# A change to a kernel

A Trainium2 kernel in Tile for eight cores. Each change is traced through the code before it is run; then its result is given, and at the end why.

## The inputs

From the reference program:

~~~python
kernel_name = 'mk_adaln_attn_ffn_d1_seqx_r8_cedd83'
~~~

The reference program's inputs, by name, type and shape, before any split over the cores:

~~~text
x: bfloat16 [32, 128, 128]
cond_1024: bfloat16 [32, 128]
L0_cond_W: bfloat16 [128, 256]
L0_cond_b: bfloat16 [128]
L0_cond_alpha: bfloat16 [128]
L0_attn_Wq: bfloat16 [128, 128]
L0_attn_bq: bfloat16 [128]
L0_attn_Wk: bfloat16 [128, 128]
L0_attn_bk: bfloat16 [128]
L0_attn_Wv: bfloat16 [128, 128]
L0_attn_bv: bfloat16 [128]
L0_attn_Wo: bfloat16 [128, 128]
L0_attn_bo: bfloat16 [128]
L0_attn_rel_k_emb: bfloat16 [257, 8]
L0_attn_rel_v_emb: bfloat16 [257, 8]
L0_cond2_Wx: bfloat16 [128, 128]
L0_cond2_Wh: bfloat16 [128, 128]
L0_cond2_b: bfloat16 [128]
L0_ffn_router_w: bfloat16 [8, 128]
L0_ffn_expert_w1: bfloat16 [8, 512, 128]
L0_ffn_expert_b1: bfloat16 [8, 512]
L0_ffn_expert_w2: bfloat16 [8, 128, 512]
L0_ffn_expert_b2: bfloat16 [8, 128]
~~~

## The kernel

This version passes the check below.

~~~python
import concourse.bass as bass
from concourse import mybir
AF = mybir.ActivationFunctionType
ALU = mybir.AluOpType
AX = mybir.AxisListType
BF = mybir.dt.bfloat16
F32 = mybir.dt.float32
U32 = mybir.dt.uint32
K1 = 7
BURN = 18
ALL8 = [list(range(8))]
def input_shard_spec():
    s = ("core_a", "core_b", "hbm")
    return {"x": (s, None, None), "cond_1024": (s, None)}
def kernel(tc, ins, outs):
    with tc.tile_pool(name="cst", bufs=1) as cst, tc.tile_pool(
        name="ps", bufs=1, space=bass.MemoryType.PSUM
    ) as psp, tc.manual_schedule():
        _kernel(tc, ins, outs, cst, psp)
def _kernel(tc, ins, outs, cst, psp):
    nc = tc.nc
    out = outs[0]
    NB = 4
    MM = nc.tensor.matmul
    V, A, G, S = nc.vector, nc.scalar, nc.gpsimd, nc.sync
    def mm(o, lhsT, rhs, start=False, stop=False):
        MM(o, lhsT=lhsT, rhs=rhs, start=start, stop=stop, skip_group_check=True)
    bank = [psp.tile([128, 512], F32, name=f"bank{i}") for i in range(8)]
    def C(shape, dt=BF, name=None):
        return cst.tile(shape, dt, name=name)
    x, cond = ins["x"], ins["cond_1024"]
    vA = C([128, 128], name="vA")
    V.memset(vA[:], 0.0)
    vB = C([128, 128], name="vB")
    V.memset(vB[:], 0.0)
    vC = C([128, 128], name="vC")
    V.memset(vC[:], 0.0)
    xn = C([128, 4, 128], name="xn")
    S.dma_start(out=xn[:], in_=x[:, :, :].rearrange("b t d -> t b d"))
    Wn = C([128, 256], name="Wn")
    A.dma_start(out=Wn[:], in_=ins["L0_cond_W"][:, :])
    S.dma_start(out=vA[0:4, :], in_=cond[:, :])
    A.dma_start(out=vA[5:6, :], in_=ins["L0_cond_b"][:].unsqueeze(0))
    S.dma_start(out=vA[4:5, :], in_=ins["L0_cond_alpha"][:].unsqueeze(0))
    dum = C([128, 2], F32, name="dum")
    V.memset(dum[:], 0.0)
    dum2 = C([128, 2], F32, name="dum2")
    A.activation(out=dum2[:, 0:1], in_=dum[:, 0:1], func=AF.Sigmoid)
    wn = {}
    for v in ["Wq", "Wk", "Wv", "Wo"]:
        wn[v] = C([128, 128], name=v + "n")
        S.dma_start(out=wn[v][:], in_=ins["L0_attn_" + v][:, :])
    for i, v in enumerate(["attn_bq", "attn_bk", "attn_bv", "attn_bo", "cond2_b"]):
        S.dma_start(out=vB[i : i + 1, :], in_=ins["L0_" + v][:].unsqueeze(0))
    tabk = C([128, 2, 8], name="tabk")
    rk = ins["L0_attn_rel_k_emb"]
    S.dma_start(out=tabk[:], in_=rk[0:256, :].rearrange("(a p) d -> p a d", a=2))
    rvr = C([128, 1024], name="rvr")
    rv = ins["L0_attn_rel_v_emb"][:, :]
    S.dma_start(out=rvr[:], in_=bass.AP(rv.tensor, 8, [[8, 128], [1, 1024]]))
    Wx = C([128, 128], name="Wx")
    S.dma_start(out=Wx[:], in_=ins["L0_cond2_Wx"][:, :])
    w1T = C([128, 1, 4096], name="w1T")
    S.dma_start_transpose(out=w1T[:], in_=ins["L0_ffn_expert_w1"][:, :, :].flatten_outer_dims())
    w2T = C([128, 4, 1024], name="w2T")
    S.dma_start_transpose(out=w2T[:], in_=ins["L0_ffn_expert_w2"][:, :, :].flatten_outer_dims())
    Wh2 = C([128, 128], name="Wh2")
    S.dma_start(out=Wh2[:], in_=ins["L0_cond2_Wh"][:, :])
    S.dma_start(out=vC[8:16, :], in_=ins["L0_ffn_router_w"][:, :])
    S.dma_start(out=vC[16:24, :], in_=ins["L0_ffn_expert_b2"][:, :])
    S.dma_start(out=vC[32:64, :], in_=ins["L0_ffn_expert_b1"][:, :].flatten().rearrange("(a m) -> a m", m=128))
    xtok = C([128, 4, 128], name="xtok")
    S.dma_start(out=xtok[:], in_=x[:, :, :].flatten().rearrange("(p i c) -> p i c", p=128, i=4))
    def sel(t, base, pat, cm, op=ALU.not_equal, fill=1.0):
        G.affine_select(out=t, in_=t, compare_op=op, fill=fill, base=base, pattern=pat, channel_multiplier=cm)
    ident = C([128, 128], name="ident")
    G.memset(ident[:], 0.0)
    sel(ident[:], 0, [[-1, 128]], 1)
    nident = C([128, 128], name="nident")
    G.memset(nident[:], 0.0)
    sel(nident[:], 0, [[-1, 128]], 1, fill=-1.0)
    def rowsel(r, n):
        return ident[:, r : r + 1].to_broadcast([128, n])
    Hb = [C([128, 4, 129], name=f"H{j}") for j in range(2)]
    Hbuf = [[Hb[j][:, b, :] for j in range(2)] for b in range(NB)]
    aA = C([128, 4, 128], name="aA")
    aB = C([128, 4, 128], name="aB")
    Q2 = C([128, 4, 8, 2, 128], name="Q2")
    Q2f = Q2[:].rearrange("d i R j q -> d (i R j q)")
    V.memset(aA[:, :, 0:1], 0.0)
    V.memset(aB[:, :, 0:1], 0.0)
    V.memset(Hb[0][:], 0.0)
    V.memset(Q2f[:, 0:2048], 0.0)
    tabz = C([128, 2, 128], name="tabz")
    RV = C([128, 64, 17], name="RV")
    vaug = C([128, 4, 16, 9], name="vaug")
    w2n = C([128, 8, 64, 2], name="w2n")
    I2 = C([128, 64], name="I2")
    WqP = [C([128, 2, 128], name=f"WqP{i}") for i in range(2)]
    mask = C([128, 16], F32, name="mask")
    J = C([128, 128], name="J")
    gate = C([128, 4, 128], name="gateb")
    iot = C([128, 8], F32, name="iot")
    G.memset(Q2f[:, 2048:5120], 0.0)
    G.memset(J[:], 0.0)
    sel(J[:], -127, [[1, 128]], 1)
    G.memset(tabz[:], 0.0)
    G.memset(Q2f[:, 5120:8192], 0.0)
    for i in range(2):
        G.memset(WqP[i][:], 0.0)
    G.memset(mask[:], 1.0)
    sel(mask[:], 0, [[-8, 16]], 1, ALU.is_ge, 0.0)
    sel(mask[:], 7, [[8, 16]], -1, ALU.is_ge, 0.0)
    G.memset(RV[:, :, 16:17], 1.0)
    G.memset(I2[:], 0.0)
    sel(I2[:], 0, [[-1, 64]], 1)
    sel(I2[:], -64, [[-1, 64]], 1)
    G.memset(vaug[:, :, :, 8:9], 1.0)
    G.memset(w2n[:], 0.0)
    xT = [C([128, 128], name=f"xT{b}") for b in range(NB)]
    WT = C([128, 256], name="WT")
    hcol = C([128, 4], name="hcol")
    alf = C([128, 1], F32, name="alf")
    leak = C([128, 2], F32, name="leak")
    for b in range(NB):
        mm(bank[b][:, 0:128], xn[:, b, :], ident[:], start=True, stop=True)
    for i in range(2):
        mm(bank[4][:, i * 128 : (i + 1) * 128], Wn[:, i * 128 : (i + 1) * 128], ident[:], start=(i == 0))
    mm(bank[5][:, 0:128], vA[:], ident[:], start=True)
    for b in range(NB):
        (V.tensor_copy if b % 2 == 0 else A.copy)(out=xT[b][:], in_=bank[b][:, 0:128])
    A.copy(out=WT[:], in_=bank[4][:, 0:256])
    V.tensor_copy(out=Hb[0][:, :, 0], in_=bank[5][:, 0:4])
    V.tensor_copy(out=alf[:], in_=bank[5][:, 4:5])
    V.tensor_copy(out=Hb[1][:, :, 0], in_=bank[5][:, 0:4])
    WhT, WzT = WT[:, 0:128], WT[:, 128:256]
    V.tensor_scalar(out=leak[:, 0:1], in0=alf[:], scalar1=-1.0, scalar2=1.0, op0=ALU.mult, op1=ALU.add)
    V.tensor_scalar(out=leak[:, 1:2], in0=alf[:], scalar1=-1.0, scalar2=None, op0=ALU.add)
    dleak = C([128, 128], name="dleak")
    V.tensor_scalar(out=dleak[:], in0=ident[:], scalar1=leak[:, 0:1], scalar2=None, op0=ALU.mult)
    ndleak = C([128, 128], name="ndleak")
    V.tensor_scalar(out=ndleak[:], in0=nident[:], scalar1=leak[:, 0:1], scalar2=None, op0=ALU.mult)
    V.tensor_copy(out=hcol[:], in_=bank[5][:, 0:4])
    nalpha = C([128, 128], name="nalpha")
    hs = C([128, 512], name="hs")
    zb = [C([128, 128], name=f"zb{b}") for b in range(NB)]
    rot = {}
    def R(tag, n=2, shape=(128, 128), dt=BF):
        l = rot.setdefault(tag, [[], 0])
        if len(l[0]) < n:
            l[0].append(C(list(shape), dt, name=f"{tag}_{len(l[0])}"))
            l[1] += 1
            return l[0][-1]
        t = l[0][l[1] % n]
        l[1] += 1
        return t
    ops = []
    LAT = {"PE": 200, "A": 150, "V": 125, "G": 140}
    def op(eng, dur, fn, deps=(), prio=0.0, release=0.0):
        ops.append([eng, dur, fn, [d for d in deps if d is not None], prio, release, None])
        return ops[-1]
    hprev = [None] * NB
    aup = [None] * NB
    bankdone = {}
    for k in range(K1 + 1):
        for b in range(NB):
            pr = k * 2000 + b * 500
            p = bank[(4 * k + b) % 6]
            H, Hn = Hbuf[b][k % 2], Hbuf[b][(k + 1) % 2]
            st = {}
            last = k == K1
            fine = k >= K1 - 1
            def pre(p=p, b=b, k=k, fine=fine):
                if k == 0 or fine:
                    mm(p[:, 0:128], WzT, xT[b][:], start=True)
                    mm(p[:, 0:128], vA[:], rowsel(5, 128))
                else:
                    mm(p[:, 0:128], ident[:], zb[b][:], start=True)
            def main(p=p, H=H, k=k, fine=fine):
                if k == 0:
                    mm(p[:, 0:1], WhT, H[:, 0:1], stop=True)
                    mm(p[:, 128:129], dleak[:], H[:, 0:1])
                    return
                mm(p[:, (0 if fine else 1) : 128], WhT, H[:, (0 if fine else 1) : 128], stop=True)
                if fine:
                    mm(p[:, 128:256], ident[:], H[:, 0:128])
                    mm(p[:, 128:256], nalpha[:], H[:, 0:128])
                else:
                    mm(p[:, 128:256], dleak[:], H[:, 0:128])
                if 0 < k < 3:
                    mm(p[:, 257:384], ndleak[:], H[:, 1:128])
            def sig(p=p, b=b, st=st):
                st["g"] = R(f"g{b}")
                A.activation(out=st["g"][:], in_=p[:, 0:128], func=AF.Sigmoid)
            def zbc(p=p, b=b):
                A.copy(out=zb[b][:], in_=p[:, 0:128])
            def um(b=b, st=st):
                st["u"] = R(f"u{b}")
                V.tensor_tensor(out=st["u"][:], in0=st["g"][:], in1=xT[b][:], op=ALU.mult)
            def ua(p=p, st=st):
                mm(p[:, 128:256], ident[:], st["u"][:], stop=True)
            def th(p=p, b=b, st=st, last=last):
                if last:
                    A.activation(out=hs[:, b * 128 : (b + 1) * 128], in_=p[:, 128:256], func=AF.Tanh)
                    return
                st["f"] = R(f"f{b}")
                A.activation(out=st["f"][:], in_=p[:, 128:256], func=AF.Tanh)
            def f2(b=b, st=st):
                st["f2"] = R(f"f2{b}")
                A.activation(out=st["f2"][:], in_=st["f"][:], func=AF.Square)
            def am(b=b, st=st, k=k):
                V.tensor_scalar(
                    out=(aB if k == 3 else aA)[:, b, 1:128],
                    in0=st["f2"][:, 1:128],
                    scalar1=leak[:, 1:2],
                    scalar2=leak[:, 0:1],
                    op0=ALU.mult,
                    op1=ALU.add,
                )
            def f2h(b=b, st=st, H=H):
                st["x"] = R(f"aH{b}")
                G.tensor_tensor(out=st["x"][:, 1:128], in0=st["f2"][:, 1:128], in1=H[:, 1:128], op=ALU.mult)
            def cf2(p=p, st=st):
                mm(p[:, 257:384], dleak[:], st["x"][:, 1:128])
            def aH(b=b, st=st, H=H, k=k):
                st["x"] = R(f"aH{b}")
                G.tensor_tensor(out=st["x"][:], in0=(aA if k == 3 else aB)[:, b, :], in1=H[:, 0:128], op=ALU.mult)
            def caH(p=p, st=st):
                mm(p[:, 256:384], nident[:], st["x"][:])
            def cf(p=p, st=st):
                mm(p[:, 256:384], ident[:], st["f"][:], stop=True)
            def sc(p=p, b=b, st=st, Hn=Hn, k=k):
                V.tensor_tensor_scan(
                    out=Hn[:, 1:129],
                    data0=(aA if k <= 3 else aB)[:, b, :],
                    data1=p[:, 256:384] if k > 0 else st["f"][:],
                    initial=0.0,
                    op0=ALU.mult,
                    op1=ALU.add,
                )
            h = hprev[b]
            o_pre = op("PE", 70 if 0 < k and not fine else 140, pre, [bankdone.get((4 * k + b) % 6)], pr - 300)
            o_main = op("PE", 200 if fine else 140, main, [o_pre, h], pr)
            o_sig = op("A", 158, sig, [o_main], pr)
            if k == 0:
                op("A", 158, zbc, [o_main], pr + 1500)
            o_u = op("V", 135, um, [o_sig], pr)
            o_x = None
            if 3 <= k < K1:
                o_aH = op("G", 383, aH, [h, aup[b]], pr)
                o_x = op("PE", 66, caH, [o_aH, o_sig], pr)
            o_ua = op("PE", 66, ua, [o_u, o_main], pr)
            o_th = op("A", 158, th, [o_ua], pr)
            if last:
                continue
            if k <= 3:
                o_f2 = op("A", 200, f2, [o_th], pr + (900 if k == 3 else 0))
                aup[b] = op("V", 223, am, [o_f2], pr + (900 if k == 3 else 0))
                if 0 < k < 3:
                    o_f2h = op("G", 383, f2h, [o_f2], pr)
                    o_x = op("PE", 66, cf2, [o_f2h], pr)
            o_cf = op("PE", 66, cf, [o_th, o_main], pr) if k > 0 else o_th
            hprev[b] = op("V", 316, sc, [o_cf, o_x] + ([aup[b]] if k != 3 else []), pr)
            bankdone[(4 * k + b) % 6] = hprev[b]
    wT3 = C([128, 3, 128], name="wT3")
    WqT, WkT, WvT = (wT3[:, i, :] for i in range(3))
    WoT = C([128, 128], name="WoT")
    vq = [C([128, 128], name=f"vq{i}") for i in range(2)]
    vcol = C([128, 8], name="vcol")
    vcc = C([128, 8], name="vcc")
    b1c = C([128, 32], F32, name="b1c")
    bocol = vcol[:, 3:4]
    rwT = vcc[:]
    Rk = C([128, 256], name="Rk")
    Wc = C([128, 128], name="Wc")
    c0 = C([128, 1], F32, name="c0")
    BG = 1e6
    def bg(eng, dur, fn, deps=(), release=0.0, prio=BG):
        return op(eng, dur, fn, deps, prio, release)
    bg("V", 170, lambda: V.tensor_scalar(out=nalpha[:], in0=nident[:], scalar1=alf[:], scalar2=None, op0=ALU.mult), release=2500)
    o1 = bg(
        "PE", 200,
        lambda: [mm(bank[6][:, i * 128 : (i + 1) * 128], wn[v][:], ident[:], start=(i == 0)) for i, v in enumerate(["Wq", "Wk", "Wv"])],
        release=2500,
    )
    o2 = bg("A", 371, lambda: A.copy(out=wT3[:].rearrange("p a b -> p (a b)"), in_=bank[6][:, 0:384]), [o1])
    def c2_():
        mm(bank[7][:, 0:128], wn["Wo"][:], ident[:], start=True)
        mm(bank[7][:, 128:256], vB[:], ident[:])
        mm(bank[7][:, 256:384], wn["Wo"][:], Wx[:])
    o3 = bg("PE", 200, c2_, release=7500)
    o4 = bg("A", 60, lambda: A.copy(out=vcol[:], in_=bank[7][:, 128:136]), [o3])
    o6 = bg("A", 158, lambda: A.copy(out=WoT[:], in_=bank[7][:, 0:128]), [o3])
    o7 = bg("A", 158, lambda: A.copy(out=Wc[:], in_=bank[7][:, 256:384]), [o3])
    def c0mm():
        mm(bank[7][:, 0:1], Wx[:], bocol, start=True)
        mm(bank[7][:, 0:1], vB[:], ident[:, 4:5], stop=True)
    o8 = bg("PE", 100, c0mm, [o4, o6, o7])
    o9 = bg("A", 60, lambda: A.copy(out=c0[:], in_=bank[7][:, 0:1]), [o8])
    o10 = bg("G", 140, lambda: G.tensor_copy(out=tabz[:, :, 0:8], in_=tabk[:]), release=5500)
    def c3_():
        mm(bank[6][:, 0:128], tabz[:, 1, :], J[:], start=True)
        mm(bank[6][:, 128:256], tabz[:, 0, :], J[:])
    o11 = bg("PE", 140, c3_, [o10, o2])
    o12 = bg("A", 264, lambda: A.copy(out=Rk[:], in_=bank[6][:, 0:256]), [o11])
    d67 = [o12, o9]
    for h in range(2):
        ox = bg(
            "PE", 265, lambda h=h: mm(bank[6 + h][:], J[:], rvr[:, h * 512 : (h + 1) * 512], start=True), [d67[h]], release=7000
        )
        for s_ in range(2):
            d67[h] = bg(
                "A", 264,
                lambda h=h, s=s_: A.copy(
                    out=RV[:, h * 32 + s * 16 : h * 32 + s * 16 + 16, 0:16],
                    in_=bank[6 + h][:, s * 256 : (s + 1) * 256].rearrange("k (n x) -> k n x", x=16),
                ),
                [ox],
            )
    cvq = []
    for hb in range(2):
        src = wT3[:, 0, :].rearrange("k (g y x) -> k g y x", g=4, y=2)[:, :, hb, :]
        for p in range(2):
            bg(
                "G", 176,
                lambda hb=hb, p=p, src=src: G.tensor_copy(
                    out=WqP[hb][:, p, 64 * p : 64 * p + 64].rearrange("k (g x) -> k g x", g=4), in_=src
                ),
                [o2],
            )
        srcb = vB[:].rearrange("k (g y x) -> k g y x", g=4, y=2)[:, :, hb, :]
        cvq.append(
            bg(
                "G", 230,
                lambda hb=hb, srcb=srcb: G.tensor_copy(
                    out=vq[hb][:].rearrange("k (p g x) -> k p g x", p=2, g=4),
                    in_=srcb.unsqueeze(1).to_broadcast([128, 2, 4, 16]),
                ),
                release=7500,
            )
        )
    for hb in range(2):
        bg("PE", 140, lambda hb=hb: mm(bank[6 + hb][:, 0:256], vq[hb][:], rowsel(0, 256), start=True), [cvq[hb], d67[hb]])
    free = {"PE": 0.0, "A": 0.0, "V": 0.0, "G": 3000.0}
    left = list(ops)
    order = []
    while left:
        best = None
        for o in left:
            if any(d[6] is None for d in o[3]):
                continue
            t = max([free[o[0]], o[5]] + [d[6] + d[1] + (20 if d[0] == o[0] else LAT[d[0]]) for d in o[3]])
            key = (t + (o[1] * 0.7 + 150 if o[4] >= BG else 0), o[4])
            if best is None or key < best[0]:
                best = (key, t, o)
        _, t, o = best
        o[6] = t
        free[o[0]] = t + o[1]
        order.append(o)
        left.remove(o)
    order.sort(key=lambda o: o[6])
    cut = max(i for i, o in enumerate(order) if o[0] == "G") + 1
    for o in order[:cut]:
        o[2]()
    with tc.collective(replica_groups=ALL8, shared_outs=[Q2[0:8]], sems=2) as cc:
        for o in order[cut:]:
            o[2]()
        hsv = hs[:].rearrange("k (j p q) -> k p j q", j=2, p=2)
        qx = [C([128, 2, 128], name=f"qx{i}") for i in range(2)]
        for hb in range(2):
            o = bank[6 + hb][:, 0:256].rearrange("m (j q) -> m j q", j=2)
            for p in range(2):
                mm(o, WqP[hb][:, p, :], hsv[:, p])
            V.tensor_copy(out=qx[hb][:].rearrange("m j q -> m (j q)"), in_=bank[6 + hb][:, 0:256])
        for hb in range(2):
            inc = cc.remote_dma_broadcast_einops(
                Q2[0:8, 2 * hb : 2 * hb + 2].rearrange("d i R j q -> d i R (j q)"),
                qx[hb][:].rearrange("m j q -> m (j q)").rearrange_multi_partition("(s d) f -> s d f", d=8),
                remote_sem=cc.sems[hb],
                rearrange="R (S i) d f -> S d i R f",
                sizes={"i": 2},
            )
            cc.wait_inc(cc.sems[hb], inc, acquire=[Q2[0:8, 2 * hb : 2 * hb + 2]])
    mm(bank[1][:], vB[:], rowsel(0, 512), start=True)
    mm(bank[1][:], WqT, hs[:], stop=True)
    mm(bank[0][:], vB[:], rowsel(1, 512), start=True)
    mm(bank[0][:], WkT, hs[:], stop=True)
    mm(bank[2][:], rowsel(2, 128), vB[:].unsqueeze(1).to_broadcast([128, 4, 128]), start=True)
    for b in range(NB):
        mm(bank[2][:, b * 128 : (b + 1) * 128], hs[:, b * 128 : (b + 1) * 128], WvT)
    qsb = C([128, 512], name="qsb")
    A.copy(out=qsb[:], in_=bank[1][:])
    kT = C([128, 512], name="kT")
    A.copy(out=kT[:], in_=bank[0][:])
    A.activation(out=dum2[:, 1:2], in_=dum[:, 0:1], func=AF.Exp)
    Qm = C([128, 16, 512], name="Qm")
    qv = qsb[:].rearrange("p (b q) -> p b q", b=4)
    for lo, hi in ((0, 32), (32, 128)):
        for h in range(16):
            eng = G if h % 5 == 4 else V
            eng.tensor_scalar(
                out=Qm[:, h, :].rearrange("p (b q) -> p b q", b=4)[:, :, lo:hi],
                in0=qv[:, :, lo:hi],
                scalar1=mask[:, h : h + 1],
                scalar2=None,
                op0=ALU.mult,
            )
    V.tensor_copy(out=vaug[:, :, :, 0:8], in_=bank[2][:].rearrange("p (b h d) -> p b h d", b=4, h=16))
    Q4 = Qm[:].rearrange("p h (b q) -> p h b q", b=4)
    Pt = C([128, 128, 64], name="Pt")
    Pf = Pt[:].rearrange("k q n -> k (q n)")
    Q2s = Q2[:].rearrange("d (j p) R t q -> d q j (p R t)", p=2)
    def s2(c):
        sb = bank[3 + c % 5]
        for j in range(8):
            q = c * 8 + j
            mm(
                sb[:, j * 64 : (j + 1) * 64],
                Rk[:, 127 - q : 255 - q],
                Q2s[:, q].rearrange("d j n -> d n j"),
                start=(j == 0),
            )
    def s1(c):
        S5 = bank[3 + c % 5][:].rearrange("k (q p h j) -> k j p q h", q=8, p=2, j=2)
        for b in range(NB):
            mm(
                S5[:, b // 2, b % 2],
                kT[:, b * 128 : (b + 1) * 128],
                Q4[:, :, b, c * 8 : c * 8 + 8].rearrange("p h q -> p q h"),
                stop=(b == 3),
            )
        A.activation(
            out=Pf[:, c * 512 : (c + 1) * 512], in_=bank[3 + c % 5][:], func=AF.Exp, scale=float(1.0 / 8**0.5)
        )
    rden = C([128, 64], F32, name="rden")
    def w2_chunk(c):
        for j in range(4):
            m = 4 * c + j
            i, o = divmod(m, 30)
            mm(
                bank[i][:, o * 17 : o * 17 + 17],
                Pf[:, m * 128 : (m + 1) * 128],
                RV[:, m, :],
                start=(o == 0),
                stop=(o == 29 or m == 63),
            )
            if o == 29 or m == 63:
                n = o + 1
                v = bank[i][:, 0 : n * 17].rearrange("p (m x) -> p m x", x=17)
                sl = slice(30 * i, 30 * i + n)
                V.reciprocal(out=rden[:, sl], in_=v[:, :, 16])
                for par in range(2):
                    rs = slice(64 * par, 64 * par + 64)
                    V.tensor_tensor(
                        out=w2n[rs, :, sl, par],
                        in0=v[rs, :, 8 * par : 8 * par + 8].rearrange("p m d -> p d m"),
                        in1=rden[rs, sl].unsqueeze(1).to_broadcast([64, 8, n]),
                        op=ALU.mult,
                    )
    for c in range(5):
        s2(c)
    for c in range(5):
        s1(c)
    for c in range(16):
        w2_chunk(c)
        if c + 5 < 16:
            s2(c + 5)
            s1(c + 5)
    A.activation(out=dum2[:, 0:1], in_=Pt[:, 127, 0:1], func=AF.Gelu)
    w2r = C([128, 8, 128], name="w2r")
    with tc.collective(replica_groups=ALL8, shared_outs=[w2r[:]], sems=1) as cc:
        inc = cc.remote_dma_broadcast_einops(
            w2r[:].rearrange("p d q -> p (d q)"),
            w2n[:].rearrange("p d m a -> p (d m a)"),
            remote_sem=cc.sems[0],
            rearrange="R (a S z) f -> S (a R z) f",
            sizes={"a": 2, "z": 8},
        )
        cc.wait_inc(cc.sems[0], inc, acquire=[w2r[:]])
    on = C([128, 512], name="on")
    rec = C([128, 64], F32, name="rec")
    pwsb = C([128, 512], name="pwsb")
    I2v = I2[:].rearrange("p (R i j) -> p i R j", i=4, j=2)
    pw = bank[2]
    pwv = pw[:].rearrange("q (i h d) -> q i h d", i=4, d=8)
    oT = C([128, 512], name="oT")
    def w1(b):
        for h in range(16):
            n = ((b % 2) * 16 + h) * 2 + b // 2
            mm(bank[3 + b][:, h * 9 : h * 9 + 9], Pt[:, :, n], vaug[:, b, h, :], start=(h == 0), stop=(h == 15))
        v = bank[3 + b][:, 0:144].rearrange("p (n d) -> p n d", d=9)
        r_ = rec[:, b * 16 : b * 16 + 16]
        V.reciprocal(out=r_, in_=v[:, :, 8])
        V.tensor_tensor(
            out=on[:, b * 128 : (b + 1) * 128].rearrange("p (n d) -> p n d", d=8),
            in0=v[:, :, 0:8],
            in1=r_.unsqueeze(2).to_broadcast([128, 16, 8]),
            op=ALU.mult,
        )
    def w2back():
        for d in range(8):
            mm(pwv[:, :, :, d], w2r[:, d, :], I2v, start=(d == 0), stop=(d == 7))
        A.copy(out=pwsb[:], in_=pw[:])
    BS = BURN
    xphi = [C([128, 128], name=f"xphi{b}") for b in range(NB)]
    xplo = [C([128, 128], name=f"xplo{b}") for b in range(NB)]
    hst = [[C([128, 64], name=f"hst{b}{j}") for j in range(2)] for b in range(NB)]
    NH = BS // 2 + 1
    for b in range(NB):
        for j in range(2):
            G.memset(hst[b][j][:], 0.0)
            G.tensor_copy(out=hst[b][j][:, 0:NH], in_=hcol[:, b : b + 1].to_broadcast([128, NH]))
    tb = [bank[0], bank[1], bank[2], bank[7]]
    def proj1(b):
        sl = slice(b * 128, (b + 1) * 128)
        mm(tb[b][:, 0:128], on[:, sl], ident[:], start=True)
        mm(tb[b][:, 0:128], pwsb[:, sl], ident[:], stop=True)
        V.tensor_copy(out=oT[:, sl], in_=tb[b][:, 0:128])
    def xpart(b):
        mm(bank[3 + b][:, 256:384], Wx[:], xT[b][:], start=True)
    def proj2(b):
        sl = slice(b * 128, (b + 1) * 128)
        xp = bank[3 + b][:, 256:384]
        mm(xp, Wc[:], oT[:, sl], stop=True)
        A.activation(out=xphi[b][:], in_=xp, func=AF.Identity, bias=c0[:])
    def proj3(b):
        V.scalar_tensor_tensor(
            out=xplo[b][:], in0=bank[3 + b][:, 256:384], scalar=c0[:], in1=xphi[b][:], op0=ALU.add, op1=ALU.subtract
        )
    mm(bank[7][:, 0:128], vC[:], ident[:], start=True, stop=True)
    V.tensor_copy(out=vcc[:], in_=bank[7][:, 8:16])
    V.tensor_copy(out=b1c[:], in_=bank[7][:, 32:64])
    w1(0)
    w1(1)
    w2back()
    w1(2)
    xpart(0)
    xpart(1)
    w1(3)
    xpart(2)
    proj1(0)
    proj1(1)
    proj2(0)
    proj1(2)
    proj2(1)
    xpart(3)
    proj1(3)
    proj2(2)
    proj2(3)
    for b in range(NB):
        proj3(b)
    h2b = C([128, 512], name="h2b")
    h2v = h2b[:].rearrange("k (y o b c) -> k b o c y", y=2, o=2, b=4)
    for s in range(BS + 2):
        cl = max(0, (BS - s + 1) // 2)
        t0 = 2 * cl - BS + s
        n = 64 - cl
        for b in range(NB):
            p = bank[2 * b + s % 2]
            xs = slice(t0, t0 + 2 * n - 1, 2)
            mm(p[:, 0:n], ident[:], xphi[b][:, xs], start=True)
            if s >= BS - 2:
                mm(p[:, 0:n], ident[:], xplo[b][:, xs])
            mm(p[:, 0:n], Wh2[:], hst[b][s % 2][:, cl:64], stop=True)
            if s == BS + 1:
                A.activation(out=h2v[:, b, 1], in_=p[:, 0:n].rearrange("k (c y) -> k c y", y=2), func=AF.Tanh)
            else:
                A.activation(out=hst[b][(s + 1) % 2][:, cl:64], in_=p[:, 0:n], func=AF.Tanh)
            if s == BS:
                G.tensor_copy(
                    out=h2v[:, b, 0], in_=hst[b][(s + 1) % 2][:].rearrange("k (c y) -> k c y", y=2)
                )
    hpb = [bank[i] for i in range(4)]
    o2b = [bank[4], bank[5]]
    hid = [None] * 32
    acc = C([128, 512], F32, name="acc")
    gatef = C([128, 4, 8], F32, name="gatef")
    G.memset(gate[:], 0.0)
    G.iota(iot[:], [[1, 8]], base=0, channel_multiplier=0, allow_small_or_imprecise_dtypes=True)
    outb = C([128, 512], name="outb")
    def hp(n):
        p = hpb[n % 4]
        pb = n % 8 == 7
        if pb:
            mm(p[:], vC[:], rowsel(32 + n, 512), start=True)
        mm(p[:], w1T[:, 0, n * 128 : (n + 1) * 128], h2b[:], start=not pb, stop=True)
        hid[n] = R("hd", 6, (128, 512))
        A.activation(out=hid[n][:], in_=p[:], func=AF.Gelu, **({} if pb else {"bias": b1c[:, n : n + 1]}))
    def second(n):
        e, f = divmod(n, 4)
        o2 = o2b[e % 2]
        for i in range(4):
            mm(
                o2[:, i * 128 : (i + 1) * 128],
                hid[n][:, i * 128 : (i + 1) * 128],
                w2T[:, f, e * 128 : (e + 1) * 128],
                start=(f == 0 and i == 0),
                stop=(f == 3),
            )
        if f == 3:
            for i in range(4):
                sl = slice(i * 128, (i + 1) * 128)
                V.scalar_tensor_tensor(
                    out=(outb if e == 7 else acc)[:, sl],
                    in0=o2[:, sl],
                    scalar=gatef[:, i, e : e + 1],
                    in1=acc[:, sl],
                    op0=ALU.mult,
                    op1=ALU.add,
                )
    def router():
        lg = bank[6]
        for i in range(4):
            mm(lg[:, i * 8 : (i + 1) * 8], h2b[:, i * 128 : (i + 1) * 128], rwT, start=(i == 0), stop=(i == 3))
        ls = C([128, 4, 8], F32, name="ls")
        V.tensor_copy(out=ls[:].rearrange("p a b -> p (a b)"), in_=lg[:, 0:32])
        m8 = C([128, 4, 8], F32, name="m8")
        i8 = C([128, 4, 8], U32, name="i8")
        for i in range(4):
            V.max(out=m8[:, i, :], in_=ls[:, i, :])
        for i in range(4):
            V.max_index(out=i8[:, i, :], in_max=m8[:, i, :], in_values=ls[:, i, :])
        dl = C([128, 4, 8], F32, name="dl")
        V.tensor_tensor(out=dl[:], in0=m8[:], in1=m8[:, :, 0:1].to_broadcast([128, 4, 8]), op=ALU.subtract)
        th = C([128, 4, 8], F32, name="th")
        A.activation(out=th[:], in_=dl[:], func=AF.Tanh, scale=0.5)
        i8f = C([128, 4, 8], F32, name="i8f")
        V.tensor_copy(out=i8f[:], in_=i8[:])
        q1 = C([128, 4, 8], F32, name="q1")
        V.tensor_scalar(out=q1[:], in0=th[:], scalar1=-1.0, scalar2=1.0, op0=ALU.mult, op1=ALU.add)
        q2 = C([128, 4, 8], F32, name="q2")
        V.reciprocal(out=q2[:], in_=q1[:])
        ex = C([128, 4, 8], F32, name="ex")
        V.scalar_tensor_tensor(out=ex[:], in0=th[:], scalar=1.0, in1=q2[:], op0=ALU.add, op1=ALU.mult)
        sm = C([128, 4, 2], F32, name="sm")
        V.tensor_reduce(out=sm[:, :, 0], in_=ex[:], axis=AX.X, op=ALU.add)
        V.tensor_reduce(out=sm[:, :, 1], in_=ex[:, :, 0:2], axis=AX.X, op=ALU.add)
        den = C([128, 4], F32, name="den")
        V.scalar_tensor_tensor(out=den[:], in0=sm[:, :, 0], scalar=1e-9, in1=sm[:, :, 1], op0=ALU.mult, op1=ALU.add)
        rd = C([128, 4], F32, name="rd")
        V.reciprocal(out=rd[:], in_=den[:])
        wj = C([128, 4, 2], F32, name="wj")
        V.tensor_tensor(out=wj[:], in0=ex[:, :, 0:2], in1=rd[:].unsqueeze(2).to_broadcast([128, 4, 2]), op=ALU.mult)
        gt = [C([128, 4, 8], F32, name=f"gt{j}") for j in range(4)]
        for j in range(2):
            V.tensor_tensor(
                out=gt[j][:],
                in0=iot[:].unsqueeze(1).to_broadcast([128, 4, 8]),
                in1=i8f[:, :, j : j + 1].to_broadcast([128, 4, 8]),
                op=ALU.is_equal,
            )
        for j in range(2):
            V.tensor_tensor(
                out=gt[2 + j][:], in0=gt[j][:], in1=wj[:, :, j : j + 1].to_broadcast([128, 4, 8]), op=ALU.mult
            )
        V.tensor_tensor(out=gatef[:], in0=gt[2][:], in1=gt[3][:], op=ALU.add)
        V.tensor_copy(out=gate[:, :, 16:24], in_=gatef[:])
    def resid():
        x1p = bank[7]
        oT4 = oT[:].rearrange("p (n i) -> p n i", i=4)
        mm(x1p[:], rowsel(3, 128), vB[:].unsqueeze(1).to_broadcast([128, 4, 128]), start=True)
        for i in range(4):
            mm(x1p[:, i * 128 : (i + 1) * 128], oT4[:, :, i], WoT[:], stop=(i == 3))
        V.tensor_tensor(out=acc[:], in0=xtok[:].rearrange("p i c -> p (i c)"), in1=x1p[:], op=ALU.add)
    def b2add():
        gT = C([128, 512], name="gT")
        for i in range(4):
            mm(bank[6][:, i * 128 : (i + 1) * 128], gate[:, i, :], ident[:], start=(i == 0), stop=(i == 3))
        V.tensor_copy(out=gT[:], in_=bank[6][:])
        for i in range(4):
            mm(
                bank[7][:, i * 128 : (i + 1) * 128],
                gT[:, i * 128 : (i + 1) * 128],
                vC[:],
                start=(i == 0),
                stop=(i == 3),
            )
        V.tensor_tensor(out=acc[:], in0=acc[:], in1=bank[7][:], op=ALU.add)
    hp(0)
    hp(1)
    for n in range(32):
        if n == 0:
            router()
            resid()
        if n + 2 < 32:
            hp(n + 2)
        if n == 3:
            b2add()
        second(n)
    every = C([128, 8, 512], name="every")
    with tc.collective(replica_groups=ALL8, shared_outs=[every[:]], sems=1) as cc:
        inc = cc.remote_dma_broadcast_einops(every[:], outb[:], remote_sem=cc.sems[0], repeat="R p f -> S p R f")
        cc.wait_inc(cc.sems[0], inc, acquire=[every[:]])
    S.dma_start(out=out[:, :, :].flatten().rearrange("(r p f) -> p r f", r=8, p=128), in_=every[:])
~~~

## The check

Each version is built for the chip and then run in the instruction-level simulator with its race detector on. The run must end, and the outputs must be finite and agree with the reference within bounds. A version can fail by a data race, a semaphore race, a deadlock, NaN or inf, wrong values, a read of memory that it has not written, or a refusal by the build. The simulator fills memory that was never written with NaN and refuses most reads of bytes that still belong to an earlier tile. Tile gives a tile its slot at its first write; tiles of one tag take their slots in the order in which the code first writes them, while other ready work may be reordered; a deadlock over slots is found when the kernel is built.

## Change 1, to the kernel above

~~~diff
--- before.py
+++ after.py
@@ -28,6 +28,11 @@
     bank = [psp.tile([128, 512], F32, name=f"bank{i}") for i in range(8)]
     def C(shape, dt=BF, name=None):
         return cst.tile(shape, dt, name=name)
+    wz = C([128, 512], name="wz")
+    nc.vector.memset(wz[:], 0.0)
+    def warm(n, bk=7, w=512):
+        for _ in range(n):
+            mm(bank[bk][:, 0:w], wz[:, 0:128], wz[:, 0:w], start=True, stop=True)
     x, cond = ins["x"], ins["cond_1024"]
     vA = C([128, 128], name="vA")
     V.memset(vA[:], 0.0)
@@ -122,11 +127,13 @@
     hcol = C([128, 4], name="hcol")
     alf = C([128, 1], F32, name="alf")
     leak = C([128, 2], F32, name="leak")
+    warm(5)
     for b in range(NB):
         mm(bank[b][:, 0:128], xn[:, b, :], ident[:], start=True, stop=True)
     for i in range(2):
         mm(bank[4][:, i * 128 : (i + 1) * 128], Wn[:, i * 128 : (i + 1) * 128], ident[:], start=(i == 0))
     mm(bank[5][:, 0:128], vA[:], ident[:], start=True)
+    warm(1)
     for b in range(NB):
         (V.tensor_copy if b % 2 == 0 else A.copy)(out=xT[b][:], in_=bank[b][:, 0:128])
     A.copy(out=WT[:], in_=bank[4][:, 0:256])
@@ -239,8 +246,8 @@
                     op1=ALU.add,
                 )
             h = hprev[b]
-            o_pre = op("PE", 70 if 0 < k and not fine else 140, pre, [bankdone.get((4 * k + b) % 6)], pr - 300)
-            o_main = op("PE", 200 if fine else 140, main, [o_pre, h], pr)
+            o_pre = op("PE", 60 if 0 < k and not fine else 120, pre, [bankdone.get((4 * k + b) % 6)], pr - 300)
+            o_main = op("PE", 180 if fine else 120, main, [o_pre, h], pr)
             o_sig = op("A", 158, sig, [o_main], pr)
             if k == 0:
                 op("A", 158, zbc, [o_main], pr + 1500)
@@ -322,11 +329,12 @@
         src = wT3[:, 0, :].rearrange("k (g y x) -> k g y x", g=4, y=2)[:, :, hb, :]
         for p in range(2):
             bg(
-                "G", 176,
+                "G", 176.5,
                 lambda hb=hb, p=p, src=src: G.tensor_copy(
                     out=WqP[hb][:, p, 64 * p : 64 * p + 64].rearrange("k (g x) -> k g x", g=4), in_=src
                 ),
                 [o2],
+                release=15500,
             )
         srcb = vB[:].rearrange("k (g y x) -> k g y x", g=4, y=2)[:, :, hb, :]
         cvq.append(
@@ -336,7 +344,7 @@
                     out=vq[hb][:].rearrange("k (p g x) -> k p g x", p=2, g=4),
                     in_=srcb.unsqueeze(1).to_broadcast([128, 2, 4, 16]),
                 ),
-                release=7500,
+                release=15500,
             )
         )
     for hb in range(2):
@@ -359,7 +367,7 @@
         order.append(o)
         left.remove(o)
     order.sort(key=lambda o: o[6])
-    cut = max(i for i, o in enumerate(order) if o[0] == "G") + 1
+    cut = max(i for i, o in enumerate(order) if o[0] == "G" and o[4] < BG) + 1
     for o in order[:cut]:
         o[2]()
     with tc.collective(replica_groups=ALL8, shared_outs=[Q2[0:8]], sems=2) as cc:
@@ -662,11 +670,12 @@
         for i in range(4):
             mm(x1p[:, i * 128 : (i + 1) * 128], oT4[:, :, i], WoT[:], stop=(i == 3))
         V.tensor_tensor(out=acc[:], in0=xtok[:].rearrange("p i c -> p (i c)"), in1=x1p[:], op=ALU.add)
-    def b2add():
-        gT = C([128, 512], name="gT")
+    gT = C([128, 512], name="gT")
+    def b2a():
         for i in range(4):
             mm(bank[6][:, i * 128 : (i + 1) * 128], gate[:, i, :], ident[:], start=(i == 0), stop=(i == 3))
         V.tensor_copy(out=gT[:], in_=bank[6][:])
+    def b2b():
         for i in range(4):
             mm(
                 bank[7][:, i * 128 : (i + 1) * 128],
@@ -684,8 +693,10 @@
             resid()
         if n + 2 < 32:
             hp(n + 2)
-        if n == 3:
-            b2add()
+        if n == 9:
+            b2a()
+        if n == 13:
+            b2b()
         second(n)
     every = C([128, 8, 512], name="every")
     with tc.collective(replica_groups=ALL8, shared_outs=[every[:]], sems=1) as cc:
~~~

### Trace

1. Hunks in order.
   - New `wz` tile (128x512 bf16), its VectorE memset, and `warm`, which writes bank 7.
   - `warm(5)` before the first transposes and `warm(1)` after them, on bank 7.
   - Model durations of `o_pre` (70/140 to 60/120) and `o_main` (200/140 to 180/120), which feed the list scheduler that fixes emission order.
   - `WqP` copies: duration 176.5 and release 15500. `vq` copies: release 7500 to 15500.
   - `cut` ignores background G ops.
   - `b2add` is split into `b2a` at n == 9 and `b2b` at n == 13; `gT` is created earlier.

2. `warm`. `wz` is set by `nc.vector.memset(wz[:], 0.0)` before any use. The operands are bf16 SBUF, and the output is 512 fp32, one bank. Does it leave anything behind in bank 7? Its next user, `c2_`, opens with `start=True` on columns 0:128, which by the Trainium skill's PSUM page clears the bits of the whole bank for the written quadrants; the later column ranges then overwrite. Nothing reads the zeros. Harmless.

3. Durations. They have no hardware effect, but `order.sort(key=lambda o: o[6])` emits instructions by modelled start, so any read-after-write missing from `deps` depends on these numbers. Which ones are missing? `o_pre` has only `bankdone.get((4 * k + b) % 6)`. For k = 1 `pre` runs `mm(p[:, 0:128], ident[:], zb[b][:], start=True)`, and `zb[b]` is written only by `zbc`, an op whose handle is not kept. Banks at k = 1 are 4, 5, 0, 1 for b = 0..3. Banks 4 and 5 have no `bankdone` entry yet, so the k = 1 `pre` of b = 0 and b = 1 has no dependency at all. Only greedy timing places it after `zbc`.

4. PE under the old durations. `pre` b0 starts at 0, `pre` b1 at 140, `main` b0 at 280, `main` b1 at 420, `pre` b2 at 560, `pre` b3 at 700, `main` b2 at 840, `main` b3 at 980, k=1 `pre` b0 at 1120 (to 1190).
   A: `sig` b0 at 280+140+200 = 620, `sig` b1 at 778, `zbc` b0 at 936, `zbc` b1 at 1094.
   The k=1 `pre` b0 at 1120 follows 936. The k=1 `pre` b1 cannot start before 1190, after 1094. Both reads are emitted after their writes.

5. PE under the new durations, key `(t, prio)`.
   - `pre` b0 0-120. Then `pre` b1 (t 120) beats `main` b0 (t 140): 120-240.
   - At 240 `main` b0 (prio 0) beats `pre` b2 (700): 240-360.
   - At 360 `main` b1 (prio 500; dependency 120+120+20 = 260): 360-480.
   - `pre` b2 480-600. At 600 `main` b2 needs 620, so `pre` b3 runs 600-720.
   - At 720 `main` b2 (1000) beats the k=1 `pre` b0 (1700): 720-840.
   - At 840 `main` b3 (1500): 840-960.
   - At 960 k=1 `pre` b0 (prio 2000-300 = 1700), duration 60: 960-1020.

6. A under the new durations.
   - `sig` b0: 240+120+200 = 560, to 718.
   - At 718 `sig` b1 (ready 680, prio 500) beats `zbc` b0 (prio 1500): 718-876.
   - At 876 `sig` b2 needs 720+120+200 = 1040, so `zbc` b0 runs 876-1034. It precedes 960, so b = 0 is still in order.
   - `zbc` b1 can start at 1034 at the earliest.

7. PE at 1020. Is there a rival for the k=1 `pre` b1? `ua` b0 needs `um` b0: 718+150 = 868, duration 135, so 1003, plus 125 gives 1128. The k=1 `main` b0 waits for the scan of k = 0. `pre` b2 at k = 1 waits for bank 0's scan. Background PE work has release 2500 or later. So the k=1 `pre` b1 takes t = 1020, below `um` b1 (876+150 = 1026), `zbc` b1 (1034) and `sig` b2 (1040). It receives start 1020 while `zbc` b1 receives 1034.

8. After the sort, `mm(p[:, 0:128], ident[:], zb[1][:], start=True)` is emitted before `A.copy(out=zb[1][:], ...)`. Does anything else fill `zb[1]`? It comes from `zb = [C([128, 128], name=f"zb{b}") ...]`; no memset or DMA touches it. Tile derives dependencies from traced order, so the later copy becomes a write after a read rather than the producer. The matmul consumes a tile never written. This is a deterministic finding, since the list scheduler is plain Python.

9. The G hunk. `aH` of k = 6 sits well before the end of the recurrence, and the `WqP`/`vq` copies start at 15500 or later. Their consumers carry `cvq` deps or are emitted after `order[cut:]`; both sources, `wT3` and `vB`, are written earlier. `WqP` is memset beforehand on G. `Q2`'s memsets precede the collective. How `tc.collective` treats unrelated G copies, if any fall inside it, is not printed.

10. `b2a`/`b2b`. Bank 6 is free after `router`, bank 7 after `resid`. `gate` and `gT` have writers before their readers. `b2b` at n = 13 adds into `acc` before the final `second(31)`; e = 0..2 have already been accumulated, and addition order only rounds differently. e == 7 writes `outb` from `acc` at n = 31, after both. No fault.

11. Weighing: the only fault found is certain on every schedule. The shortened model durations move the k=1 `pre` of b = 1 to 1020, ahead of its `zbc` at 1034, so `zb[1]` is read before any write. The forecast is a refusal or NaN from that unwritten read, best named as a read of memory never written.

Verdict before the run: it reads memory that it has not written, or goes out of bounds (chance of passing: 5 in 100).

### Result

The version read memory that it had not written, or went out of bounds.

~~~text
concourse.bass_interp.WorkerFailure: Worker process crashed during simulation: 1 (exit code 1), 2 (exit code 1), 3 (exit code 1), 4 (exit code 1), 5 (exit code 1), 6 (exit code 1), 7 (exit code 1), 8 (exit code 1)
Worker 1 raised RuntimeError: Attempt to read data for sbuf tensor zb1_250 (id: 56) accessed memory that's uninitialized
(The other workers' errors are in this exception's `raised`, and on stderr.)
~~~

## Trying a fix

Step 8, with steps 5 to 7, found it: zb1_250 is zb[1], read by the k=1 pre at 1020, before zbc at 1034. A repair can supply the missing dependency; likewise for zbc's bank read before reuse and main's read of nalpha.

~~~diff
--- before.py
+++ after.py
@@ -170,4 +170,6 @@
     aup = [None] * NB
     bankdone = {}
+    zdone = [None] * 6
+    o_na = op("V", 170, lambda: V.tensor_scalar(out=nalpha[:], in0=nident[:], scalar1=alf[:], scalar2=None, op0=ALU.mult), (), 1e6, 2500)
     for k in range(K1 + 1):
         for b in range(NB):
@@ -247,9 +249,10 @@
                 )
             h = hprev[b]
-            o_pre = op("PE", 60 if 0 < k and not fine else 120, pre, [bankdone.get((4 * k + b) % 6)], pr - 300)
-            o_main = op("PE", 180 if fine else 120, main, [o_pre, h], pr)
+            bi = (4 * k + b) % 6
+            o_pre = op("PE", 60 if 0 < k and not fine else 120, pre, [bankdone.get(bi), zdone[b], zdone[bi]], pr - 300)
+            o_main = op("PE", 180 if fine else 120, main, [o_pre, h, o_na if fine else None], pr)
             o_sig = op("A", 158, sig, [o_main], pr)
             if k == 0:
-                op("A", 158, zbc, [o_main], pr + 1500)
+                zdone[b] = op("A", 158, zbc, [o_main], pr + 1500)
             o_u = op("V", 135, um, [o_sig], pr)
             o_x = None
@@ -285,5 +288,4 @@
     def bg(eng, dur, fn, deps=(), release=0.0, prio=BG):
         return op(eng, dur, fn, deps, prio, release)
-    bg("V", 170, lambda: V.tensor_scalar(out=nalpha[:], in0=nident[:], scalar1=alf[:], scalar2=None, op0=ALU.mult), release=2500)
     o1 = bg(
         "PE", 200,
~~~

Every pre from k=1 on now starts after the zbc that fills its zb[b] and after the zbc that reads its bank, and main at k=6 and 7 starts after nalpha, whatever the durations. All edges point to ops made earlier, so the list still empties. No tile is added. What remains is the moved schedule, with the WqP and vq copies now released at 15500, which the early crash left untested. Chance of passing: 88 in 100.

The patched version passed the check.

The run confirms that the patched emission order ends without an unwritten read and with outputs in bounds; it was not run on a chip. The `zdone[b]` edge cures the fault. The patch keeps the change's durations and gives up only the modelled early start of the k = 1 `pre`. No run tested `zdone[bi]` or `o_na` alone, so neither is proven necessary. The `zdone[b]` edge at k = 6 and 7 is superfluous, since those `pre` calls read `xT`.

## Why change 1 failed

The deciding rule comes from the code: the list scheduler respects only the edges in `deps`, and `order.sort(key=lambda o: o[6])` emits by modelled start. Before the change the old durations alone protected the pair: `zbc` of b = 1 at 1094, its k = 1 `pre` no earlier than 1190. A chip would be harmed too: the emitted program multiplies whatever bytes lie in `zb[1]`. How far the outputs would move was not run.

The trace in hindsight. The forecast before the first run was right. Step 7 decided it, and step 8 turned the two start times into an unwritten read. The recount agrees: A runs 560, 718, 876, 1034, and PE reaches 960 and then 1020. The result settles step 11's "refusal or NaN" as a refused read of the tile of b = 1. It names no other tile, which fits b = 0 staying in order at 876 against 960. The patched version keeps the releases of the `WqP` and `vq` copies and the new `cut`, and the check met no fault there.

To carry over. When cost-model durations change in a kernel whose emission order is sorted by modelled start times, check that every sorted op that writes a tile or bank which another op then reads or writes, and every sorted op that reads a tile or bank which another op then overwrites, stands in the later op's dependency list, directly or through another op, and recompute the start times of any pair for which it does not.
